# Stacked graph layers: normalised convolutions, gated recurrent propagation, grouped node MLP fusion

A Trainium2 kernel in raw Bass, and a series of changes to it. Each change is traced through the code, then its result is given.

The kernel gives each engine its own instruction stream and runs three phases, driven by `run_a`, `run_b` and `run_c`, each with peeled first and last steps around a hardware loop. Phase A takes four graphs a step through two graph layers, with VectorE adding residuals into `WS0` and `WS1`, computing statistics with `norm` and normalising with `apply`, while GpSimd computes the reciprocal deviation in `rstd`. Phase B alternates two sets of buffers through a gated recurrent layer, with TensorE working on fp32 operands split into high and low parts. Phase C takes eight graphs a step through a per-group two-layer network whose PSUM results ScalarE and VectorE evacuate. Order between engines, and most order between dependent instructions of one engine, is carried by counted semaphores, with most phase A buffers held in two or four slots.

## The inputs

The reference program's inputs, by name, type and shape:

~~~text
x: float32 [128, 128, 128]
adj: float32 [128, 128, 128]
nodemask: float32 [128, 128]
L0_gnn_W: float32 [128, 128]
L0_gnn_bias: float32 [128]
L0_gnn_prelu_a: float32 []
L1_gnn_weight: float32 [128, 128]
L1_gnn_bias: float32 [128]
L2_gnn_weight: float32 [5, 128, 128]
L2_gnn_w_ih: float32 [384, 128]
L2_gnn_w_hh: float32 [384, 128]
L2_gnn_b_ih: float32 [384]
L2_gnn_b_hh: float32 [384]
L3_gnn_W1: float32 [5, 128, 256]
L3_gnn_b1: float32 [5, 256]
L3_gnn_W2: float32 [5, 256, 128]
L3_gnn_b2: float32 [5, 128]
L3_gnn_fusion_w: float32 [5]
~~~

## The kernel

This version passes the check below. Parts that the changes do not touch are left out, as marked.

~~~python
from contextlib import ExitStack
import concourse.bass as bass
from concourse import mybir
ALU = mybir.AluOpType
ACT = mybir.ActivationFunctionType
F32 = mybir.dt.float32
F32R = mybir.dt.float32r
F16 = mybir.dt.float16
AX_X = mybir.AxisListType.X
P = 128
EPS = 1e-5
RUNS = [[(0, 25)], [(0, 9)], [(0, 1), (9, 6)], [(6, 3), (12, 3)], [(3, 3), (9, 3)]]
SIZES = [sum(n for _, n in runs) for runs in RUNS]
OFFS = [sum(SIZES[:g]) for g in range(len(SIZES))]
SLOTS = sum(SIZES)
NODES = SIZES[0]
NG = len(RUNS)
SQ = [n * n for n in SIZES]
SQ_OFFS = [sum(SQ[:g]) for g in range(NG)]
def graph_stack_kernel(nc, x, adj, nodemask, w0, bias0, prelu_a, w1, bias1, gw, w_ih, w_hh,
                       b_ih, b_hh, l3_w1, l3_b1, l3_w2, l3_b2, fusion_w, out):
    B, N, D = x.shape
    L = gw.shape[0]
    G4 = 4
    STEPS_A = B // G4
    ITERS = B // (2 * G4)
    G8 = 8
    STEPS_C = B // G8
    GATE = 3 * D
    HC = l3_w1.shape[2] // P
    SL8 = G8 * SLOTS
    SMALL = 6 + NG + NG * HC
    assert N == P and D == P
    an_dram = nc.dram_tensor("an_dram", (B, sum(SQ)), F32, kind="Internal").ap()
# ... lines 35 to 38 left out
    with ctx:
        def sem(name):
            return ctx.enter_context(nc.semaphore(name))
        def sb(name, shape, dt=F32, scope=ctx):
            return scope.enter_context(nc.sbuf_tensor(name, shape, dt))
# ... lines 44 to 66 left out
        bank = [ctx.enter_context(nc.psum_tensor(f"bank{i}", [P, 512], F32)) for i in range(6)]
        bank67 = ctx.enter_context(nc.psum_tensor("bank67", [P, 1024], F32))
# ... lines 69 to 83 left out
        ADJ = [sb(f"adj{i}", [P, G4 * N], scope=sa) for i in range(4)]
        X0 = [sb(f"x0_{i}", [P, G4 * D], scope=sa) for i in range(4)]
        ADJT = [sb(f"adjT{i}", [P, G4 * N], scope=sa) for i in range(4)]
# ... lines 87 to 89 left out
        U = sb("u", [P, G4 * D], scope=sa)
        V = sb("v", [P, G4 * D], scope=sa)
# ... lines 92 to 104 left out
        ADJR = [sb(f"adjr{s}", [P, G4 * N], scope=sbb) for s in range(2)]
        A16 = [sb(f"a16_{s}", [P, G4 * N], F16, scope=sbb) for s in range(2)]
        X2S = [sb(f"x2s{s}", [P, G4 * D], scope=sbb) for s in range(2)]
        HT = [sb(f"ht{s}", [P, G4 * N], scope=sbb) for s in range(2)]
        HT_HI = [sb(f"hth{s}", [P, G4 * N], F32R, scope=sbb) for s in range(2)]
        HT_LO = [sb(f"htl{s}", [P, G4 * N], F32R, scope=sbb) for s in range(2)]
        PT_HI = [sb(f"pth{s}", [P, G4 * N], F32R, scope=sbb) for s in range(2)]
        PT_LO = [sb(f"ptl{s}", [P, G4 * N], F32R, scope=sbb) for s in range(2)]
        HN_HI = [sb(f"hnh{s}", [P, G4 * D], F16, scope=sbb) for s in range(2)]
        HN_LO = [sb(f"hnl{s}", [P, G4 * D], F16, scope=sbb) for s in range(2)]
        RT = [sb(f"rt{s}", [P, G4 * N], scope=sbb) for s in range(2)]
        ZW = [sb(f"zw{s}", [P, G4 * N], scope=sbb) for s in range(2)]
        ZH = [sb(f"zh{s}", [P, G4 * N], scope=sbb) for s in range(2)]
        WB = [sb(f"wb{s}", [P, G4 * N], scope=sbb) for s in range(2)]
        YB = [sb(f"yb{s}", [P, G4 * D], scope=sbb) for s in range(2)]
        STB = [sb(f"stb{s}", [P, G4 * 6], scope=sbb) for s in range(2)]
        MVB = [sb(f"mvb{s}", [P, G4 * 2], scope=sbb) for s in range(2)]
        VEB = [sb(f"veb{s}", [P, G4], scope=sbb) for s in range(2)]
        RSB = [sb(f"rsb{s}", [P, G4], scope=sbb) for s in range(2)]
        sbb.close()
        X3S = sb("x3s", [P, G8 * D])
        SP_T = sb("sp_t", [P, SL8])
        HID = [sb(f"hid{c}", [P, SL8]) for c in range(HC)]
        TT = sb("tt", [P, SL8])
        TN = sb("tn", [P, G8 // 2 * P])
        OT = sb("ot", [P, SL8])
        YO = sb("yo", [P, 2 * G8 * D])
        STC = sb("stc", [P, G8 * 6])
        MVC = sb("mvc", [P, 2 * G8 * 2])
        VEC = sb("vec", [P, G8])
        RSC = sb("rsc", [P, 2 * G8])
# ... lines 136 to 162 left out
        def sem2(name):
            return [sem(f"{name}{s}") for s in range(2)]
# ... lines 165 to 182 left out
        def steps_a(role):
            last_lag = 4
            total = STEPS_A + last_lag
            def peeled(k):
                role(k, k % 4, lambda lag: 0 <= k - lag < STEPS_A)
            return peeled, total
        def run_a(eng, role):
            peeled, total = steps_a(role)
            for k in range(4):
                peeled(k)
            with eng.Fori(1, STEPS_A // 4) as j:
                for m in range(4):
                    role(j * 4 + m, m, lambda lag: True)
            for k in range(STEPS_A, total):
                peeled(k)
        items = [(s, l) for l in range(L) for s in range(2)]
        def run_b(eng, half_step):
            def body(it, last):
                for j, (s, l) in enumerate(items):
                    if j + 1 < len(items):
                        first = (*items[j + 1], it)
                    else:
                        first = None if last else (*items[0], it + 1)
                    third = None
                    if j == 0:
                        third = "last" if not (isinstance(it, int) and it == 0) else None
                        third = (1, L - 1, it - 1) if third else None
                        if isinstance(it, int) and it == 0:
                            third = None
                    elif items[j - 1][1] == L - 1:
                        third = (*items[j - 1], it)
                    half_step(first, (s, l, it), third)
            half_step((*items[0], 0), None, None)
            body(0, False)
            with eng.Fori(1, ITERS - 1) as it:
                body(it, False)
            body(ITERS - 1, True)
            half_step(None, None, (1, L - 1, ITERS - 1))
        def run_c(eng, step):
            for k in range(2):
                step(k, k, lambda lag: k - lag >= 0)
            with eng.Fori(1, STEPS_C // 2) as j:
                for m in range(2):
                    step(j * 2 + m, m, lambda lag: True)
            for k in range(STEPS_C, STEPS_C + 2):
                step(k, k % 2, lambda lag: k - lag < STEPS_C)
        def wait_apart(eng, signal, value):
            eng.wait_ge(w_ident, 2)
            eng.wait_ge(signal, value)
        def cols(t, i):
            return t[:, i * P:(i + 1) * P]
        def bc4(t):
            return t[:, :].unsqueeze(1).to_broadcast([P, G4, D])
        def v4(t):
            return t.rearrange("p (s d) -> p s d", s=G4)
        @block.sync
        def _(sp):
# ... lines 240 to 247 left out
            sp.dma_start(small[3:6, :], b_hh.rearrange("(g p) -> g p", p=P)).then_inc(w_ld_tr, 16)
            sp.dma_start(small[6:6 + NG, :], l3_b2).then_inc(w_ld_tr, 16)
            sp.dma_start(small[6 + NG:SMALL, :], l3_b1.rearrange("g (c p) -> (g c) p", p=P)).then_inc(w_ld_tr, 16)
            sp.dma_start(w0_sb[:, :], w0).then_inc(w_ld_misc, 16)
            sp.dma_start(w1_sb[:, :], w1).then_inc(w_ld_misc, 16)
# ... lines 253 to 255 left out
            def load_a(k, m, has):
                if not has(0):
                    return
                if not (isinstance(k, int) and k < 4):
                    sp.wait_ge(a_w0, k - 3)
                sp.dma_start(v4(ADJ[m][:, :]), adj_nm[:, bass.ds(k * G4, G4), :]).then_inc(a_ld[m], 16)
                sp.dma_start(v4(X0[m][:, :]), x_nm[:, bass.ds(k * G4, G4), :]).then_inc(a_ld[m], 16)
            for k in range(4):
                load_a(k, k, lambda lag: True)
# ... lines 265 to 274 left out
            def load_b(s, it):
                if not (isinstance(it, int) and it == 0):
                    sp.wait_ge(b_t0[s], it)
                    sp.wait_ge(b_hnl[s], L * it - (L - 1))
                    sp.wait_ge(b_a16[s], it)
                q = it * 2 + s
                sp.dma_start(X2S[s][:, :], x2[:, bass.ds(q * G4 * D, G4 * D)]).then_inc(b_ldx[s], 16)
                sp.dma_start(v4(ADJR[s][:, :]), adj_nm[:, bass.ds(q * G4, G4), :]).then_inc(b_lda[s], 16)
            sp.wait_ge(w_v, W_AN)
            sp.dma_start(an_dram, anT[:, :]).then_inc(an_st, 16)
            sp.wait_ge(a_x2, STEPS_A)
            for s in range(2):
                load_b(s, 0)
# ... lines 288 to 321 left out
            for i in range(2):
                sp.wait_ge(c_out[i], 16 * (STEPS_C // 2))
        @block.gpsimd
        def _(pool):
            nc.gpsimd.memset(ident[:, :], 0.0).then_inc(w_ident, 1)
            pool.wait_ge(w_ident, 1)
            nc.gpsimd.affine_select(out=ident[:, :], in_=ident[:, :], compare_op=ALU.not_equal, fill=1.0,
                                    base=0, pattern=[[-1, P]], channel_multiplier=1).then_inc(w_ident, 1)
            nc.gpsimd.memset(half[:, :], -0.5).then_inc(w_consts, 1)
            nc.gpsimd.memset(half53[:, :], -0.5).then_inc(w_consts, 1)
            nc.gpsimd.memset(eps[:, :], EPS).then_inc(w_consts, 1)
            pool.wait_ge(w_consts, 3)
            pool.wait_ge(w_v, W_DEG)
            nc.gpsimd.tensor_tensor(dinv[:, :], deg[:, :], half53[:, :], ALU.pow).then_inc(w_pow, 1)
            def rstd(mv, ve, rs, n, s_mv, at, s_ve, s_rs):
                pool.wait_ge(s_rs, at - 1)
                pool.wait_ge(s_mv, at)
                nc.gpsimd.tensor_tensor(ve[:, :], mv.rearrange("p (s t) -> p s t", t=2)[:, :, 1],
                                        eps[:, 0:n], ALU.add).then_inc(s_ve, 1)
                pool.wait_ge(s_ve, at)
                nc.gpsimd.tensor_tensor(rs, ve[:, :], half[:, 0:n], ALU.pow).then_inc(s_rs, 1)
            def step_a(k, m, has):
                if has(2):
                    pool.wait_ge(a_x1, k - 1)
                    nc.gpsimd.tensor_tensor(v4(X1B[m % 2][:, :]), v4(X1[(m - 2) % 4][:, :]),
                                            bc4(bias1_bc), ALU.add).then_inc(a_x1b, 1)
                if has(1):
                    rstd(MV0[(m - 1) % 2][:, :], VE0, RS0[(m - 1) % 2][:, :], G4, a_mv0, k, a_ve0, a_rs0)
                if has(3):
                    rstd(MV1[(m - 3) % 2][:, :], VE1, RS1[(m - 3) % 2][:, :], G4, a_mv1, k - 2, a_ve1, a_rs1)
            pool.wait_ge(w_ld_misc, 16 * 7)
            run_a(pool, step_a)
            pool.wait_ge(a_x2, STEPS_A)
            for h in range(2):
                w = B // 2 * SLOTS
                nc.gpsimd.memset(n2[:, h * w:(h + 1) * w], 0.0).then_inc(n2_zero, 1)
                nc.gpsimd.memset(mt[:, h * w:(h + 1) * w], 0.0).then_inc(n2_zero, 1)
            def half_b(first, second, third):
                if first:
                    s, l, it = first
                    n1 = it * L + l + 1
                    pool.wait_ge(b_hth[s], n1)
                    nc.gpsimd.tensor_tensor(HT_LO[s][:, :], HT[s][:, :], HT_HI[s][:, :].bitcast(F32),
                                            ALU.subtract).then_inc(b_htl[s], 1)
                if second:
                    s, l, it = second
                    n1 = it * L + l + 1
                    pool.wait_ge(b_z[s], n1)
                    nc.gpsimd.tensor_tensor(ZH[s][:, :], ZW[s][:, :], HT[s][:, :], ALU.mult)\
                      .then_inc(b_zh[s], 1)
                    nc.gpsimd.tensor_scalar(WB[s][:, :], ZW[s][:, :], -1.0, 1.0, ALU.mult, ALU.add)\
                      .then_inc(b_w[s], 1)
                if third:
                    s, l, it = third
                    rstd(MVB[s][:, :], VEB[s], RSB[s][:, :], G4, b_mv[s], it + 1, b_ve[s], b_rs[s])
            run_b(pool, half_b)
            def step_c(k, m, has):
                if has(2):
                    rstd(MVC[:, m * G8 * 2:(m + 1) * G8 * 2], VEC, RSC[:, m * G8:(m + 1) * G8], G8,
                         c_mv, k - 1, c_ve, c_rs)
            run_c(pool, step_c)
        @block.scalar
        def _(act):
            act.wait_ge(w_tr, 1)
            nc.scalar.activation(maskT[:, :], bank[5][:, 0:P], ACT.Copy).then_inc(w_ev, 1)
            nc.scalar.activation(wT[:, 0:3 * P], bank[6][:, 0:3 * P], ACT.Copy).then_inc(w_ev, 1)
            nc.scalar.activation(wT[:, 3 * P:7 * P], bank[4][:, :], ACT.Copy).then_inc(w_ev, 1)
            nc.scalar.activation(wT[:, 7 * P:8 * P], bank[5][:, P:2 * P], ACT.Copy).then_inc(w_ev, 1)
            nc.scalar.activation(smallT[:, :], bank[5][:, 2 * P:2 * P + SMALL], ACT.Copy).then_inc(w_ev, 1)
            nc.scalar.activation(wh_hi[:, :], bank[7][:, 0:3 * P], ACT.Copy).then_inc(w_hi, 1)
            for l in range(L):
                act.wait_ge(w_prod, l + 1)
                nc.scalar.activation(wx_hi[:, l * GATE:(l + 1) * GATE], bank[l][:, 0:GATE], ACT.Copy)\
                  .then_inc(w_hi, 1)
            act.wait_ge(w_v, W_FMX)
            nc.scalar.activation(fw[:, :], fw[:, :], ACT.Exp, bias=fmx[:, 0:1], accum_out=fsum[:, 0:1])\
              .then_inc(w_exp, 1)
            def step_a(k, m, has):
                if has(0):
                    act.wait_ge(a_tadj, k + 1)
                    if has(4):
                        act.wait_ge(a_y1, k - 3)
                    nc.scalar.activation(ADJT[m][:, :], bank[0][:, :], ACT.Copy).then_inc(a_adjT, 1)
                if has(2):
                    act.wait_ge(a_y1, k - 1)
                    nc.scalar.activation(YT1[:, :], bank[3][:, :], ACT.Copy).then_inc(a_yT1, 1)
                if has(0):
                    act.wait_ge(a_y0, k + 1)
                    nc.scalar.activation(YT0[:, :], bank[1][:, :], ACT.Copy).then_inc(a_yT0, 1)
            run_a(act, step_a)
            def half_b(first, second, third):
                if second:
                    s, l, it = second
                    n1 = it * L + l + 1
                    act.wait_ge(b_R[s], n1)
                    nc.scalar.activation(RT[s][:, :], bank[4 * s + 0][:, :], ACT.Sigmoid,
                                         bias=brz[:, 0:1]).then_inc(b_r[s], 1)
                if first:
                    s, l, it = first
                    n1 = it * L + l + 1
                    if l == 0:
                        act.wait_ge(b_ldx[s], 16 * it + 16)
                        nc.scalar.activation(HN_HI[s][:, :], X2S[s][:, :], ACT.Copy).then_inc(b_hnh[s], 1)
                        act.wait_ge(b_t0[s], it + 1)
                        nc.scalar.activation(HT[s][:, :], bank[4 * s + 3][:, :], ACT.Copy)\
                          .then_inc(b_h0[s], 1)
                        act.wait_ge(b_h0[s], it + 1)
                    else:
                        act.wait_ge(b_tp[s], n1 - 1)
                        nc.scalar.activation(HN_HI[s][:, :], bank[4 * s + 3][:, :], ACT.Copy)\
                          .then_inc(b_hnh[s], 1)
                    nc.scalar.activation(HT_HI[s][:, :], HT[s][:, :], ACT.Copy).then_inc(b_hth[s], 1)
                if second:
                    s, l, it = second
                    n1 = it * L + l + 1
                    act.wait_ge(b_Z[s], n1)
                    nc.scalar.activation(ZW[s][:, :], bank[4 * s + 1][:, :], ACT.Sigmoid,
                                         bias=brz[:, 1:2]).then_inc(b_z[s], 1)
                if first:
                    s, l, it = first
                    n1 = it * L + l + 1
                    act.wait_ge(b_at[s], n1)
                    nc.scalar.activation(PT_HI[s][:, :], bank[4 * s + 3][:, :], ACT.Copy)\
                      .then_inc(b_ph[s], 1)
                if second:
                    s, l, it = second
                    n1 = it * L + l + 1
                    act.wait_ge(b_t2[s], n1)
                    nc.scalar.activation(RT[s][:, :], RT[s][:, :], ACT.Tanh, bias=bih[:, 2:3])\
                      .then_inc(b_n[s], 1)
            act.wait_ge(w_v, W_BRZ)
            act.wait_ge(a_x2, STEPS_A)
            run_b(act, half_b)
            def sl(t, g):
                return t.rearrange("p (s c) -> p s c", c=SLOTS)[:, :, OFFS[g]:OFFS[g] + SIZES[g]]
            def step_c(k, m, has):
                if has(1):
                    act.wait_ge(c_n, k)
                    nc.scalar.activation(TN[0:2 * SLOTS, :], bank[4][0:2 * SLOTS, :], ACT.Copy)\
                      .then_inc(c_tn, 1)
                if has(0):
                    act.wait_ge(c_s, k + 1)
                    nc.scalar.activation(SP_T[:, :], bank[0][:, 0:SL8], ACT.Copy).then_inc(c_st, 1)
                if has(1):
                    act.wait_ge(c_o, k)
                    for g in range(NG):
                        nc.scalar.activation(sl(OT[:, :], g), sl(bank[5][:, 0:SL8], g), ACT.Relu,
                                             bias=nwb2[:, g:g + 1], scale=nw[:, g:g + 1]).then_inc(c_ro, 1)
                if has(0):
                    act.wait_ge(c_h[0], k + 1)
                    for g in range(NG):
                        nc.scalar.activation(sl(HID[0][:, :], g), sl(bank[1][:, 0:SL8], g), ACT.Relu,
                                             bias=b1T[:, g * HC:g * HC + 1]).then_inc(c_rh[0], 1)
                    act.wait_ge(c_t, k + 1)
                    nc.scalar.activation(TT[:, :], bank[3][:, 0:SL8], ACT.Copy).then_inc(c_tt, 1)
            for s in range(2):
                act.wait_ge(b_x3[s], ITERS)
            run_c(act, step_c)
        @block.vector
        def _(dve):
            def norm(tile, st, mv, n, s_in, at, s_bs, s_mv):
                wait_apart(dve, s_in, at)
                for i in range(n):
                    last = nc.vector.bn_stats(st[:, 6 * i:6 * i + 6], tile[:, i * D:(i + 1) * D])
                last.then_inc(s_bs, 1)
                wait_apart(dve, s_bs, at)
                for i in range(n):
                    last = nc.vector.bn_aggr(mv[:, 2 * i:2 * i + 2], st[:, 6 * i:6 * i + 6])
                last.then_inc(s_mv, 1)
            def apply(dst, tile, mv, rs, n, s_rs, at, s_out):
                dve.wait_ge(s_rs, at)
                for i in range(n):
                    last = nc.vector.tensor_scalar(dst(i), tile[:, i * D:(i + 1) * D], mv[:, 2 * i:2 * i + 1],
                                                   rs[:, i:i + 1], ALU.subtract, ALU.mult)
                last.then_inc(s_out, 1)
            dve.wait_ge(w_hi, 1)
            nc.vector.tensor_tensor(wh_lo[:, :], bank[7][:, 0:3 * P], wh_hi[:, :].bitcast(F32),
                                    ALU.subtract).then_inc(w_lo, 1)
            for l in range(L):
                dve.wait_ge(w_hi, l + 2)
                sl = slice(l * GATE, (l + 1) * GATE)
                nc.vector.tensor_tensor(wx_lo[:, sl], bank[l][:, 0:GATE], wx_hi[:, sl].bitcast(F32),
                                        ALU.subtract).then_inc(w_lo, 1)
            count = [0]
            def link(ins):
                count[0] += 1
                ins.then_inc(w_v, 1)
                dve.wait_ge(w_v, count[0])
# ... lines 510 to 551 left out
            link(nc.vector.reciprocal(fsum[:, :], fsum[:, :]))
            link(nc.vector.tensor_scalar(nw[:, :], fw[:, :], fsum[:, 0:1], None, ALU.mult))
            link(nc.vector.tensor_tensor(nwb2[:, :], nw[:, :], b2T[:, :], ALU.mult))
            assert count[0] == W_ALL
            dve.wait_ge(w_ld_misc, 16 * 7)
            def step_a(k, m, has):
                if has(2):
                    p = m % 2
                    apply(lambda i: cols(X1[(m - 2) % 4], i), WS0[p], MV0[p], RS0[p], G4, a_rs0, k - 1, a_x1)
                if has(1):
                    p = (m - 1) % 2
                    dve.wait_ge(a_z0, k)
                    nc.vector.tensor_tensor(v4(U[:, :]), v4(bank[2][:, :]), bc4(bias0_bc), ALU.add)\
                      .then_inc(a_u, 1)
                    dve.wait_ge(a_u, k)
                    nc.vector.tensor_scalar(V[:, :], U[:, :], 0.0, alpha[:, 0:1], ALU.min, ALU.mult)\
                      .then_inc(a_m, 1)
                    dve.wait_ge(a_m, k)
                    nc.vector.scalar_tensor_tensor(V[:, :], U[:, :], 0.0, V[:, :], ALU.max, ALU.add)\
                      .then_inc(a_v, 1)
                    dve.wait_ge(a_v, k)
                    if has(3):
                        dve.wait_ge(a_x1, k - 2)
                    nc.vector.tensor_tensor(WS0[p][:, :], V[:, :], X0[(m - 1) % 4][:, :], ALU.add)\
                      .then_inc(a_w0, 1)
                    norm(WS0[p], ST0, MV0[p], G4, a_w0, k, a_bs0, a_mv0)
                if has(3):
                    p = (m - 3) % 2
                    dve.wait_ge(a_z1, k - 2)
                    dve.wait_ge(a_x1b, k - 2)
                    if has(5):
                        dve.wait_ge(a_x2, k - 4)
                    nc.vector.tensor_tensor(WS1[p][:, :], bank[4][:, :], X1B[p][:, :], ALU.add)\
                      .then_inc(a_w1, 1)
                    norm(WS1[p], ST1, MV1[p], G4, a_w1, k - 2, a_bs1, a_mv1)
                if has(4):
                    p = m % 2
                    apply(lambda i: x2[:, bass.ds(((k - 4) * G4 + i) * D, D)], WS1[p], MV1[p], RS1[p], G4,
                          a_rs1, k - 3, a_x2)
            run_a(dve, step_a)
            def half_b(first, second, third):
                if second:
                    s, l, it = second
                    n1 = it * L + l + 1
                    dve.wait_ge(b_r[s], n1)
                    nc.vector.scalar_tensor_tensor(RT[s][:, :], bank[4 * s + 2][:, :], bhh[:, 2:3],
                                                   RT[s][:, :], ALU.add, ALU.mult).then_inc(b_t1[s], 1)
                if first:
                    s, l, it = first
                    n1 = it * L + l + 1
                    if l == 0:
                        dve.wait_ge(b_lda[s], 16 * it + 16)
                        nc.vector.tensor_scalar(A16[s][:, :], ADJR[s][:, :], 0.0, None, ALU.not_equal)\
                          .then_inc(b_a16[s], 1)
                        dve.wait_ge(b_hnh[s], n1)
                        nc.vector.tensor_tensor(HN_LO[s][:, :], X2S[s][:, :], HN_HI[s][:, :], ALU.subtract)\
                          .then_inc(b_hnl[s], 1)
                    else:
                        dve.wait_ge(b_hnh[s], n1)
                        nc.vector.tensor_tensor(HN_LO[s][:, :], bank[4 * s + 3][:, :], HN_HI[s][:, :],
                                                ALU.subtract).then_inc(b_hnl[s], 1)
                if second:
                    s, l, it = second
                    n1 = it * L + l + 1
                    dve.wait_ge(b_t1[s], n1)
                    dve.wait_ge(b_I[s], n1)
                    nc.vector.tensor_tensor(RT[s][:, :], bank[4 * s + 3][:, :], RT[s][:, :], ALU.add)\
                      .then_inc(b_t2[s], 1)
                if first:
                    s, l, it = first
                    n1 = it * L + l + 1
                    dve.wait_ge(b_ph[s], n1)
                    nc.vector.tensor_tensor(PT_LO[s][:, :], bank[4 * s + 3][:, :],
                                            PT_HI[s][:, :].bitcast(F32), ALU.subtract).then_inc(b_pl[s], 1)
                if third:
                    s, l, it = third
                    q = it * 2 + s
                    apply(lambda i: x2[:, bass.ds((q * G4 + i) * D, D)], YB[s], MVB[s], RSB[s], G4,
                          b_rs[s], it + 1, b_x3[s])
                if second:
                    s, l, it = second
                    n1 = it * L + l + 1
                    dve.wait_ge(b_n[s], n1)
                    dve.wait_ge(b_w[s], n1)
                    nc.vector.tensor_tensor(RT[s][:, :], RT[s][:, :], WB[s][:, :], ALU.mult)\
                      .then_inc(b_q[s], 1)
                    dve.wait_ge(b_q[s], n1)
                    nc.vector.tensor_tensor(HT[s][:, :], RT[s][:, :], ZH[s][:, :], ALU.add)\
                      .then_inc(b_h[s], 1)
                    if l == L - 1:
                        q = it * 2 + s
                        dve.wait_ge(b_tp[s], n1)
                        for i in range(G4):
                            last = nc.vector.scalar_tensor_tensor(
                                cols(YB[s], i), cols(bank[4 * s + 3], i), maskT[:, bass.ds(q * G4 + i, 1)],
                                x2[:, bass.ds((q * G4 + i) * D, D)], ALU.mult, ALU.add)
                        last.then_inc(b_y[s], 1)
                        norm(YB[s], STB[s], MVB[s], G4, b_y[s], it + 1, b_bs[s], b_mv[s])
            run_b(dve, half_b)
            def step_c(k, m, has):
                if has(2):
                    dve.wait_ge(c_f, k - 1)
                    xs = x2[0:NODES, bass.ds((k - 2) * G8 * D, G8 * D)]
                    nc.vector.tensor_tensor(xs, bank67[0:NODES, :], xs, ALU.add).then_inc(c_x, 1)
                    wait_apart(dve, c_x, k - 1)
                    for i in range(G8):
                        last = nc.vector.bn_stats(STC[:, 6 * i:6 * i + 6],
                                                  x2[:, bass.ds(((k - 2) * G8 + i) * D, D)])
                    last.then_inc(c_bs, 1)
                    wait_apart(dve, c_bs, k - 1)
                    for i in range(G8):
                        last = nc.vector.bn_aggr(MVC[:, (m * G8 + i) * 2:(m * G8 + i) * 2 + 2],
                                                 STC[:, 6 * i:6 * i + 6])
                    last.then_inc(c_mv, 1)
                if has(0):
                    dve.wait_ge(c_h[1], k + 1)
                    for g in range(NG):
                        v = HID[1][:, :].rearrange("p (s c) -> p s c", c=SLOTS)
                        pv = bank[2][:, 0:SL8].rearrange("p (s c) -> p s c", c=SLOTS)
                        nc.vector.tensor_scalar(v[:, :, OFFS[g]:OFFS[g] + SIZES[g]],
                                                pv[:, :, OFFS[g]:OFFS[g] + SIZES[g]],
                                                b1T[:, g * HC + 1:g * HC + 2], 0.0, ALU.add, ALU.max)\
                          .then_inc(c_rh[1], 1)
                if has(2):
# ... lines 676 to 685 left out
                if has(1):
                    ov = OT[:, :].rearrange("p (s c) -> p s c", c=SLOTS)
                    dve.wait_ge(c_ro, NG * k)
                    done = 0
                    for g in range(1, NG):
                        at = OFFS[g]
                        for n0, cnt in RUNS[g]:
                            if done:
                                dve.wait_ge(c_add, (k - 1) * ADDS + done)
                            nc.vector.tensor_tensor(ov[:, :, n0:n0 + cnt], ov[:, :, n0:n0 + cnt],
                                                    ov[:, :, at:at + cnt], ALU.add).then_inc(c_add, 1)
                            at += cnt
                            done += 1
            run_c(dve, step_c)
        @block.tensor
        def _(pe):
# ... lines 702 to 718 left out
            pe.wait_ge(w_ld_misc, 16 * 7)
            def four(dst, lhs, rhs, signal):
                for i in range(G4):
                    last = mm(cols(dst, i), lhs(i), rhs(i), start=True, stop=True)
                last.then_inc(signal, 1)
            def step_a(k, m, has):
                if has(0):
# ... lines 726 to 731 left out
                if has(2):
                    pe.wait_ge(a_x1, k - 1)
                    mp = (m - 2) % 4
                    four(bank[3], lambda i: cols(X1[mp], i), lambda i: cols(ADJT[mp], i), a_y1)
# ... lines 736 to 749 left out
            def split(dst, w_h, w_l, col, h, lo, start, stop, mid=None):
                mm(dst[:, :], w_h[:, col:col + P], h[:, :], start=start, stop=False)
                mm(dst[:, :], w_l[:, col:col + P], h[:, :], start=False, stop=False)
                if mid:
                    mid()
                return mm(dst[:, :], w_h[:, col:col + P], lo[:, :], start=False, stop=stop)
            def half_b(first, second, third):
                if second:
                    s, l, it = second
                    split(bank[4 * s + 3], wx_hi, wx_lo, l * GATE + 2 * P, PT_HI[s], PT_LO[s], True, True)\
                        .then_inc(b_I[s], 1)
                if first:
                    s, l, it = first
                    n1 = it * L + l + 1
                    if l == 0:
                        pe.wait_ge(b_ldx[s], 16 * it + 16)
                        if not (isinstance(it, int) and it == 0):
                            pe.wait_ge(b_y[s], it)
                        for i in range(G4):
                            last = nc.tensor.transpose(cols(bank[4 * s + 3], i), cols(X2S[s], i), ident[:, :])
                        last.then_inc(b_t0[s], 1)
                if second:
                    s, l, it = second
                    split(bank[4 * s + 1], wx_hi, wx_lo, l * GATE + P, PT_HI[s], PT_LO[s], False, True)\
                        .then_inc(b_Z[s], 1)
                if first:
                    s, l, it = first
                    n1 = it * L + l + 1
                    if l == 0:
                        pe.wait_ge(b_a16[s], it + 1)
                        pe.wait_ge(b_h0[s], it + 1)
                    pe.wait_ge(b_hnl[s], n1)
                    for i in range(G4):
                        mm(cols(bank[4 * s + 3], i), cols(HN_HI[s], i), cols(A16[s], i), start=True, stop=False)
                        last = mm(cols(bank[4 * s + 3], i), cols(HN_LO[s], i), cols(A16[s], i),
                                  start=False, stop=True)
                    last.then_inc(b_at[s], 1)
                    pe.wait_ge(b_hth[s], n1)
                    lo = [lambda: pe.wait_ge(b_htl[s], n1), None, None]
                    for b, g in ((0, 0), (1, 1), (2, 2)):
                        split(bank[4 * s + b], wh_hi, wh_lo, g * P, HT_HI[s], HT_LO[s], True, g == 2, lo[b])
                    pe.wait_ge(b_ph[s], n1)
                    split(bank[4 * s + 0], wx_hi, wx_lo, l * GATE, PT_HI[s], PT_LO[s], False, True,
                          lambda: pe.wait_ge(b_pl[s], n1)).then_inc(b_R[s], 1)
                if second:
                    s, l, it = second
                    n1 = it * L + l + 1
                    pe.wait_ge(b_h[s], n1)
                    for i in range(G4):
                        last = nc.tensor.transpose(cols(bank[4 * s + 3], i), cols(HT[s], i), ident[:, :])
                    last.then_inc(b_tp[s], 1)
            pe.wait_ge(a_x2, STEPS_A)
            run_b(pe, half_b)
            def sl(t, g):
                return t.rearrange("p (s c) -> p s c", c=SLOTS)[:, :, OFFS[g]:OFFS[g] + SIZES[g]]
            W2 = 2 * SLOTS
            def step_c(k, m, has):
# ... lines 807 to 826 left out
                if has(1):
                    pe.wait_ge(c_tn, k)
                    for i in range(G8 // 2):
                        last = mm(bank[5][:, i * W2:(i + 1) * W2], TN[0:W2, i * P:(i + 1) * P],
                                  n2[0:W2, bass.ds(((k - 1) * (G8 // 2) + i) * W2, W2)], start=True, stop=True)
                    last.then_inc(c_o, 1)
                if has(0):
                    pe.wait_ge(c_st, k + 1)
                    for c in range(HC):
                        for g in range(NG):
                            last = mm(sl(bank[1 + c][:, 0:SL8], g), v1[:, (g * HC + c) * P:(g * HC + c + 1) * P],
                                      sl(SP_T[:, :], g), start=True, stop=True)
                        last.then_inc(c_h[c], 1)
                    for g in range(NG):
                        for c in range(HC):
                            pe.wait_ge(c_rh[c], NG * k + g + 1)
                            last = mm(sl(bank[3][:, 0:SL8], g), v2[:, (g * HC + c) * P:(g * HC + c + 1) * P],
                                      sl(HID[c][:, :], g), start=c == 0, stop=c == HC - 1)
                    last.then_inc(c_t, 1)
            pe.wait_ge(l3_ld, 16 * L3_LOADS)
# ... lines 847 to 849 left out
W_BRZ, W_FMX, W_DEG, W_AN, W_ALL = 1, 3, 8, 12, 15
ADDS = sum(len(r) for r in RUNS[1:])
L3_LOADS = sum(len(r) for r in RUNS) + 2 * NG
_INS = ['x', 'adj', 'nodemask', 'L0_gnn_W', 'L0_gnn_bias', 'L0_gnn_prelu_a', 'L1_gnn_weight', 'L1_gnn_bias',
        'L2_gnn_weight', 'L2_gnn_w_ih', 'L2_gnn_w_hh', 'L2_gnn_b_ih', 'L2_gnn_b_hh', 'L3_gnn_W1', 'L3_gnn_b1',
        'L3_gnn_W2', 'L3_gnn_b2', 'L3_gnn_fusion_w']
def kernel(**inputs):
# ... lines 857 to 862 left out
    for name in _INS:
# ... lines 864 to 867 left out
        args.append(nc.dram_tensor(f"in_{name}_dram", a.shape, _mybir.dt.from_np(a.dtype), kind="ExternalInput").ap())
    shape = tuple(inputs['x'].shape)
    args.append(nc.dram_tensor("out_0_dram", shape, _mybir.dt.float32, kind="ExternalOutput").ap())
# ... lines 871 to 874 left out
~~~

## The check

Each version is built for the chip and then run in the instruction-level simulator with its race detector on. The run must end, and the outputs must be finite and agree with the reference within bounds. A version can fail by a data race (a PSUM bank conflict among them), a semaphore race, a deadlock, NaN or inf, wrong values, a read of memory that it has not written, or a refusal by the build. The simulator fills memory that was never written with NaN and refuses most reads of bytes that still belong to an earlier tile.

## Change 1, to the kernel above

~~~diff
--- before.py
+++ after.py
@@ -484,7 +484,7 @@
                 for i in range(n):
                     last = nc.vector.bn_stats(st[:, 6 * i:6 * i + 6], tile[:, i * D:(i + 1) * D])
                 last.then_inc(s_bs, 1)
-                wait_apart(dve, s_bs, at)
+                dve.wait_ge(s_bs, at)
                 for i in range(n):
                     last = nc.vector.bn_aggr(mv[:, 2 * i:2 * i + 2], st[:, 6 * i:6 * i + 6])
                 last.then_inc(s_mv, 1)
@@ -570,8 +570,6 @@
                     nc.vector.scalar_tensor_tensor(V[:, :], U[:, :], 0.0, V[:, :], ALU.max, ALU.add)\
                       .then_inc(a_v, 1)
                     dve.wait_ge(a_v, k)
-                    if has(3):
-                        dve.wait_ge(a_x1, k - 2)
                     nc.vector.tensor_tensor(WS0[p][:, :], V[:, :], X0[(m - 1) % 4][:, :], ALU.add)\
                       .then_inc(a_w0, 1)
                     norm(WS0[p], ST0, MV0[p], G4, a_w0, k, a_bs0, a_mv0)
~~~

The change replaces `wait_apart` by a plain `dve.wait_ge` on `s_bs` in `norm` and drops the `a_x1` wait ahead of the add into `WS0[p]`. Two things are to be checked: whether every `bn_stats` result in `st` has landed before `bn_aggr` reads it, and whether the earlier `apply` has finished reading `WS0[p]` before the add overwrites it.

`norm` issues four `bn_stats` into `st` and attaches `then_inc(s_bs, 1)` to the last. Each value of `at` belongs to one call, so `s_bs` reaches `at` only with this call's fourth `bn_stats`. VectorE's queue is strict FIFO and an attached increment fires on completion, as the PSUM page of the Trainium skill states, so the first three are done too. `wait_apart` is the same wait behind `eng.wait_ge(w_ident, 2)`, which `norm` has already passed in `wait_apart(dve, s_in, at)`. `bn_aggr` reads four landed results.

At step k the add writes `WS0[(m - 1) % 2]`, and the `apply` that last read this slot ran at step k - 1. Behind that `apply` VectorE issues, at step k, the write of `U` and two writes of `V`, the last of which raises `a_v` to k. `dve.wait_ge(a_v, k)` stands in the same `has(1)` block as the add, so it precedes every add, looped or peeled. Its increment comes from an instruction queued behind all four reads, so the slot is free.

Verdict: it passes the check.

Result: the version passed the check.

## Change 2, to the kernel above

This one passes the check and is taken as given; a later change starts from it.

~~~diff
--- before.py
+++ after.py
@@ -219,16 +219,16 @@
             body(ITERS - 1, True)
             half_step(None, None, (1, L - 1, ITERS - 1))
         def run_c(eng, step):
-            for k in range(2):
-                step(k, k, lambda lag: k - lag >= 0)
-            with eng.Fori(1, STEPS_C // 2) as j:
+            for k in range(4):
+                step(k, k % 2, lambda lag: k - lag >= 0)
+            with eng.Fori(2, STEPS_C // 2) as j:
                 for m in range(2):
                     step(j * 2 + m, m, lambda lag: True)
             for k in range(STEPS_C, STEPS_C + 2):
                 step(k, k % 2, lambda lag: k - lag < STEPS_C)
         def wait_apart(eng, signal, value):
+            eng.wait_ge(signal, value)
             eng.wait_ge(w_ident, 2)
-            eng.wait_ge(signal, value)
         def cols(t, i):
             return t[:, i * P:(i + 1) * P]
         def bc4(t):
@@ -334,7 +334,6 @@
             pool.wait_ge(w_v, W_DEG)
             nc.gpsimd.tensor_tensor(dinv[:, :], deg[:, :], half53[:, :], ALU.pow).then_inc(w_pow, 1)
             def rstd(mv, ve, rs, n, s_mv, at, s_ve, s_rs):
-                pool.wait_ge(s_rs, at - 1)
                 pool.wait_ge(s_mv, at)
                 nc.gpsimd.tensor_tensor(ve[:, :], mv.rearrange("p (s t) -> p s t", t=2)[:, :, 1],
                                         eps[:, 0:n], ALU.add).then_inc(s_ve, 1)
@@ -558,6 +557,10 @@
                 if has(2):
                     p = m % 2
                     apply(lambda i: cols(X1[(m - 2) % 4], i), WS0[p], MV0[p], RS0[p], G4, a_rs0, k - 1, a_x1)
+                if has(4):
+                    p = m % 2
+                    apply(lambda i: x2[:, bass.ds(((k - 4) * G4 + i) * D, D)], WS1[p], MV1[p], RS1[p], G4,
+                          a_rs1, k - 3, a_x2)
                 if has(1):
                     p = (m - 1) % 2
                     dve.wait_ge(a_z0, k)
@@ -570,8 +573,6 @@
                     nc.vector.scalar_tensor_tensor(V[:, :], U[:, :], 0.0, V[:, :], ALU.max, ALU.add)\
                       .then_inc(a_v, 1)
                     dve.wait_ge(a_v, k)
-                    if has(3):
-                        dve.wait_ge(a_x1, k - 2)
                     nc.vector.tensor_tensor(WS0[p][:, :], V[:, :], X0[(m - 1) % 4][:, :], ALU.add)\
                       .then_inc(a_w0, 1)
                     norm(WS0[p], ST0, MV0[p], G4, a_w0, k, a_bs0, a_mv0)
@@ -579,15 +580,9 @@
                     p = (m - 3) % 2
                     dve.wait_ge(a_z1, k - 2)
                     dve.wait_ge(a_x1b, k - 2)
-                    if has(5):
-                        dve.wait_ge(a_x2, k - 4)
                     nc.vector.tensor_tensor(WS1[p][:, :], bank[4][:, :], X1B[p][:, :], ALU.add)\
                       .then_inc(a_w1, 1)
                     norm(WS1[p], ST1, MV1[p], G4, a_w1, k - 2, a_bs1, a_mv1)
-                if has(4):
-                    p = m % 2
-                    apply(lambda i: x2[:, bass.ds(((k - 4) * G4 + i) * D, D)], WS1[p], MV1[p], RS1[p], G4,
-                          a_rs1, k - 3, a_x2)
             run_a(dve, step_a)
             def half_b(first, second, third):
                 if second:
~~~

## Change 3, on top of change 2

~~~diff
--- before.py
+++ after.py
@@ -227,8 +227,8 @@
             for k in range(STEPS_C, STEPS_C + 2):
                 step(k, k % 2, lambda lag: k - lag < STEPS_C)
         def wait_apart(eng, signal, value):
+            eng.wait_ge(w_ident, 2)
             eng.wait_ge(signal, value)
-            eng.wait_ge(w_ident, 2)
         def cols(t, i):
             return t[:, i * P:(i + 1) * P]
         def bc4(t):
@@ -573,6 +573,8 @@
                     nc.vector.scalar_tensor_tensor(V[:, :], U[:, :], 0.0, V[:, :], ALU.max, ALU.add)\
                       .then_inc(a_v, 1)
                     dve.wait_ge(a_v, k)
+                    if has(3):
+                        dve.wait_ge(a_x1, k - 2)
                     nc.vector.tensor_tensor(WS0[p][:, :], V[:, :], X0[(m - 1) % 4][:, :], ALU.add)\
                       .then_inc(a_w0, 1)
                     norm(WS0[p], ST0, MV0[p], G4, a_w0, k, a_bs0, a_mv0)
@@ -580,6 +582,8 @@
                     p = (m - 3) % 2
                     dve.wait_ge(a_z1, k - 2)
                     dve.wait_ge(a_x1b, k - 2)
+                    if has(5):
+                        dve.wait_ge(a_x2, k - 4)
                     nc.vector.tensor_tensor(WS1[p][:, :], bank[4][:, :], X1B[p][:, :], ALU.add)\
                       .then_inc(a_w1, 1)
                     norm(WS1[p], ST1, MV1[p], G4, a_w1, k - 2, a_bs1, a_mv1)
@@ -659,8 +663,8 @@
                                                  STC[:, 6 * i:6 * i + 6])
                     last.then_inc(c_mv, 1)
                 if has(0):
-                    dve.wait_ge(c_h[1], k + 1)
                     for g in range(NG):
+                        dve.wait_ge(c_h[1], NG * k + g + 1)
                         v = HID[1][:, :].rearrange("p (s c) -> p s c", c=SLOTS)
                         pv = bank[2][:, 0:SL8].rearrange("p (s c) -> p s c", c=SLOTS)
                         nc.vector.tensor_scalar(v[:, :, OFFS[g]:OFFS[g] + SIZES[g]],
@@ -827,11 +831,10 @@
                     last.then_inc(c_o, 1)
                 if has(0):
                     pe.wait_ge(c_st, k + 1)
-                    for c in range(HC):
-                        for g in range(NG):
-                            last = mm(sl(bank[1 + c][:, 0:SL8], g), v1[:, (g * HC + c) * P:(g * HC + c + 1) * P],
-                                      sl(SP_T[:, :], g), start=True, stop=True)
-                        last.then_inc(c_h[c], 1)
+                    for g in range(NG):
+                        for c in range(HC):
+                            mm(sl(bank[1 + c][:, 0:SL8], g), v1[:, (g * HC + c) * P:(g * HC + c + 1) * P],
+                               sl(SP_T[:, :], g), start=True, stop=True).then_inc(c_h[c], 1)
                     for g in range(NG):
                         for c in range(HC):
                             pe.wait_ge(c_rh[c], NG * k + g + 1)
~~~

The change restores the `wait_apart` order and the `a_x1` and `a_x2` waits, makes TensorE signal `c_h[c]` per group, and has VectorE wait per group. Two things are to be checked: whether VectorE's `c_h[1]` wait covers the group it reads from `bank[2]`, and whether ScalarE's `c_h[0]` wait at `k + 1` covers every group it reads from `bank[1]`.

TensorE now goes group by group, `c` = 0 before `c` = 1, and every matmul raises its `c_h[c]`, so a step adds `NG` = 5 to each. VectorE's target `NG * k + g + 1` is the count of group g's own matmul, so the columns it reads are written. Later groups' matmuls still go into `bank[2]` during that read, and no wait holds them.

ScalarE still asks `c_h[0]` for `k + 1`. At k = 0 that is 1, met by group 0's matmul alone, while four more matmuls into `bank[1]` follow without a wait. `SL8` = 424 fp32 columns are 1,696 bytes, so all five groups lie in one 2 KiB bank. By the PSUM page of the Trainium skill, two engines on one bank and quadrant at once collide whichever columns they touch.

ScalarE's first Relu therefore reads `bank[1]` against TensorE's writes, and groups 1 to 4 can be read before they exist. `bank[2]` carries the same bank fault, met second because each group's `c` = 0 matmul signals first.

Verdict: it fails with a data race.

Result: the version failed with a data race.

~~~text
PsumBankConflict: PSUM bank conflict (core 0): Activation READ(bank1) and the earlier PE WRITE(bank1) both use PSUM bank 1, partitions 0-31, and nothing orders them: the earlier instruction is PE instruction #5603 and engine Activation is only synchronized with PE instructions through #5595. Two engines may not access one 2048-byte PSUM bank within the same 32-partition quadrant at the same time, reads included and whether or not their bytes overlap (here partitions 0-127 on PE and 0-127 on Activation): the bank is one single-ported RAM per partition and the hardware does not arbitrate. On trn2 the NEFF runs to completion and NRT reports TRAINIUM_NC_ERROR_TYPE_PSUM_COLLISION (NRT_EXEC_COMPLETED_WITH_ERR, code 1004), a colliding read can return corrupted data and a colliding Activation or DVE write is mostly dropped; measured for every pairing of a PE write, an Activation read or write and a DVE read or write in one block, clean across quadrants and across banks. Order the two with a semaphore wait, or put them on different banks. (neuron-cc's scheduler fences such pairs, in a pass concourse does not run; Tile serializes the accesses to each PSUM bank.)
[cut]
~~~

## Change 4, to the kernel above

~~~diff
--- before.py
+++ after.py
@@ -579,8 +579,6 @@
                     p = (m - 3) % 2
                     dve.wait_ge(a_z1, k - 2)
                     dve.wait_ge(a_x1b, k - 2)
-                    if has(5):
-                        dve.wait_ge(a_x2, k - 4)
                     nc.vector.tensor_tensor(WS1[p][:, :], bank[4][:, :], X1B[p][:, :], ALU.add)\
                       .then_inc(a_w1, 1)
                     norm(WS1[p], ST1, MV1[p], G4, a_w1, k - 2, a_bs1, a_mv1)
~~~

The change removes VectorE's `a_x2` wait ahead of the add that writes `WS1[p]` in `step_a`. Two things are to be checked: whether the previous step's `apply` has finished reading `WS1[p]` before that add overwrites it, in looped and peeled steps, and whether the same `apply` has finished reading `MV1[p]` before `norm` writes it again.

The slot `WS1[p]` written at step k was read by the four `tensor_scalar`s of the `x2` `apply` that ends step k - 1. In a looped step the `has(1)` block lies between, and its waits on `a_u`, `a_m` and `a_v` at k count VectorE instructions queued behind those reads. At k = STEPS_A + 1, `has(1)` asks k - 1 < STEPS_A and is false, while `has(3)` still holds. Before the add VectorE waits for `a_rs0` at STEPS_A, then `a_z1` and `a_x1b` at STEPS_A - 1. The first follows from step STEPS_A's `MV0` statistics, the others from the `X1` issued at that step's start; all stand ahead of its `x2` `apply`. No count covers the reads, so the write of `WS1[0]` races with them. VectorE's strict FIFO queues the add behind the reads, but the detector requires a semaphore.

`MV1[p]` is written by `bn_aggr` after `norm` has waited for `a_w1` at k - 2, which the add itself raises from behind the `apply`. That buffer stays ordered, but the add comes first.

Verdict: it fails with a data race.

Result: the version failed with a data race.

~~~text
RaceCondition: Single-core race (core 0)
WRITE(ws1_0) without proper synchronization with prior op READ(ws1_0) which is DVE instruction #937, but this WRITE is only synchronized with DVE instructions through #932.
Prior Instruction I-1754 : DVE TensorScalarPtr wait:S[a_rs1]>=29 out=[dt.float32@x2_set+14336:[[16384, 128], [1, 128]]] in=[dt.float32@ws1_0_set:[[512, 128], [1, 128]], dt.float32@mv1_0_set:[[8, 128], [1, 1]], dt.float32@rs1_0_set:[[4, 128], [1, 1]]] op0=AluOpType.subtract reverse0=False op1=AluOpType.mult reverse1=False apply_transpose=False is_tensor_scalar_addr=False is_scalar_tensor_tensor=False is_tensor_tensor_scan=False negate_second_output=False 
[cut]
~~~
